# A change to a kernel

A Trainium2 kernel in raw Bass. Each change is traced through the code before it is run; then its result is given, and at the end why.

## The inputs

From the reference program:

~~~python
kernel_name = 'mk_adj_preln_d2_adj_r2_da2dc6'
_drawn_inputs = setup_inputs
def setup_inputs(seed: int=0):
    np.random.seed(seed)
    _w = jnp.asarray
    def _rec_inputs():
        import jax
        import jax.numpy as jnp
        _gk = jax.random.key(seed)
        x = -0.0002037 + 1 * jax.random.normal(jax.random.fold_in(_gk, 1), (5000, 128), jnp.float32)
        _a = jax.random.bernoulli(jax.random.fold_in(_gk, 2), 0.0004, (5000, 5000))
        _a = jnp.logical_or(_a, jnp.swapaxes(_a, -1, -2))
        _a = jnp.logical_or(_a, jnp.eye(5000, dtype=bool))
        _af = _a.astype(jnp.float32)
        adj = _af
        return (x, adj)
    x, adj = _rec_inputs()
    def _L0_gnn_setup():
        import jax, jax.numpy as jnp
        import numpy as np
        N = 5000
        F = 128
        C = 16
        AL = 0.1
        EPS = 1e-12
        key = jax.random.key(seed)
        k1, k2, k3, k4 = jax.random.split(key, 4)
        A = (jax.random.uniform(k1, (N, N)) > 0.99).astype(jnp.float32)
        x = jax.random.normal(k2, (N, F), dtype=jnp.float32)
        h0 = jax.random.normal(k3, (N, F), dtype=jnp.float32)
        labels = jax.random.randint(k4, (N,), 0, C)
        y = jax.nn.one_hot(labels, C, dtype=jnp.float32)
        return {'input': x, 'A': A, 'h0': h0, 'y': y}
    _L0_gnn_all = _L0_gnn_setup()
    _L0_gnn_in = {k: v for k, v in _L0_gnn_all.items() if k in ('h0', 'y')}
    del _L0_gnn_all
    def _L1_gnn_setup():
        import jax, jax.numpy as jnp
        import numpy as np
        N = 5000
        NFEAT = 128
        NHID = 128
        key = jax.random.key(seed)
        k1, k2, k3, k4 = jax.random.split(key, 4)
        x = jax.random.normal(k1, (N, NFEAT), dtype=jnp.float32)
        adj = jax.random.uniform(k2, (N, N), dtype=jnp.float32)
        stdv = 1.0 / np.sqrt(NHID)
        weight = jax.random.uniform(k3, (2 * NFEAT, NHID), dtype=jnp.float32, minval=-stdv, maxval=stdv)
        bias = jax.random.uniform(k4, (NHID,), dtype=jnp.float32, minval=-stdv, maxval=stdv)
        return {'x': x, 'adj': adj, 'weight': weight, 'bias': bias}
    _L1_gnn_all = _L1_gnn_setup()
    _L1_gnn_in = {k: v for k, v in _L1_gnn_all.items() if k in ('weight', 'bias')}
    del _L1_gnn_all
    return {'x': x, 'adj': adj, 'L0_gnn_h0': _L0_gnn_in['h0'], 'L0_gnn_y': _L0_gnn_in['y'], 'L1_gnn_weight': _L1_gnn_in['weight'], 'L1_gnn_bias': _L1_gnn_in['bias']}
def setup_inputs(seed=0):
    import zlib
    import numpy as np
    out = dict(_drawn_inputs(seed))
    spreads = {}
    factors = {'L1_gnn_bias': 3.172}
    for name, (base, spread) in spreads.items():
        noise = np.random.default_rng([zlib.crc32(name.encode()), seed]).standard_normal(out[name].shape)
        drawn = base * np.exp(spread * noise) if base else spread * noise
        out[name] = jnp.asarray(drawn.astype(out[name].dtype))
    for name, factor in factors.items():
        out[name] = (out[name] * factor).astype(out[name].dtype)
    return out
~~~

## The kernel

This version passes the check below. Parts that the changes do not touch are left out, as marked.

~~~python
from contextlib import ExitStack
import concourse.bass as bass
from concourse import mybir
F32 = mybir.dt.float32
F16 = mybir.dt.float16
BF16 = mybir.dt.bfloat16
F8 = mybir.dt.float8e4
U8 = mybir.dt.uint8
U32 = mybir.dt.uint32
I32 = mybir.dt.int32
ALU = mybir.AluOpType
ACT = mybir.ActivationFunctionType
AX = mybir.AxisListType
P = 128
LN_EPS = 1e-5
L1_EPS = 1e-12
ALPHA = 0.1
def binary_path(nc, x, adj, h0, y, weight, bias, out, unfit):
    N, F = x.shape
    C = y.shape[1]
    FULL = N // P
    REST = N - FULL * P
    TILES = FULL + 1
    SIDE = 4
    WIDE = SIDE * P
    STRIPS = TILES // SIDE
    LAST = STRIPS - 1
    CHUNK = 8
    CHUNKS = TILES // CHUNK
    BANKS = 4
    MASKS = 4
    SLOTS = 8
    LAG = 3
    SUM = 2 * F + 1
# ... lines 35 to 40 stand in the diff
    def parts(s):
        return [nodes_of(SIDE * s + a) if isinstance(s, int) else P for a in range(SIDE)]
    def wide(s):
        return sum(parts(s))
    ctx = ExitStack()
    with ctx:
        def sb(name, shape, dt=F32):
            return ctx.enter_context(nc.sbuf_tensor(name, shape, dt))
        def bank(name):
            return ctx.enter_context(nc.psum_tensor(name, [P, WIDE], F32))
        def sem(name):
            return ctx.enter_context(nc.semaphore(name))
        raw = sb("raw", [P, CHUNKS, SIDE, CHUNK * P])
        first = sb("first", [P, TILES, SUM], F16)
        second = sb("second", [P, TILES, 2 * F], F16)
        nodes = sb("nodes", [P, TILES, F])
        kept = sb("kept", [P, TILES, WIDE], F8)
        label_row = sb("label_row", [P, TILES * P], BF16)
        mask = sb("mask", [P, MASKS, WIDE], BF16)
        masked = sb("masked", [P, SLOTS, WIDE], F8)
        sums = sb("sums", [P, SIDE, SUM])
        labels = sb("labels", [P, TILES, C])
# ... lines 63 to 75 stand in the diff
        equal = sb("equal", [P, TILES])
        some_all = sb("some_all", [P, STRIPS, TILES])
# ... lines 78 to 89 stand in the diff
        own, own_t, support_t, partial, result = (spare[:, k * WIDE:(k + 1) * WIDE] for k in range(5))
        inner, outer = (spare[:, k * WIDE:k * WIDE + STRIPS * TILES] for k in (5, 6))
        kept_slots = raw[:, :, :, :].rearrange("p c a f -> p (c a f)").bitcast(F8)
        def kept_slot(k):
            return kept_slots[:, k * TILES * WIDE:(k + 1) * TILES * WIDE].rearrange("p (t i) -> p t i", i=WIDE)
# ... lines 95 to 117 stand in the diff
        joined = sem("joined")
        turned = sem("turned")
        kept_ready = sem("kept_ready")
        mask_made = sem("mask_made")
        masked_ready = sem("masked_ready")
        summed = sem("summed")
        counted = sem("counted")
        sums_copied = sem("sums_copied")
        norm_ready = sem("norm_ready")
# ... lines 127 to 132 stand in the diff
        supported = sem("supported")
        product = sem("product")
        result_ready = sem("result_ready")
        stored = sem("stored")
        pool_counts = sem("pool_counts")
        product_read = sem("product_read")
        added = sem("added")
        passed = {e: sem(f"passed_{e}") for e in ("sp", "pe", "act", "v", "pool")}
# ... lines 141 to 143 left out
        def by_tile(ap):
            return ap[0:FULL * P, :].rearrange("(t p) f -> p t f", p=P)
# ... lines 146 to 151 left out
        def over_strips2(eng, body, after_first=None):
            body(LAST, 0, 0, SIDE - 1)
            if after_first:
                after_first()
            with eng.Fori(0, LAST // KEPT) as r:
                for k in range(KEPT):
                    body(r * KEPT + k, r * KEPT + (k + 1), r, k)
        def first_of(s):
            return isinstance(s, int) and s == 0
# ... lines 161 to 174 left out
            return ap[:, :, :].rearrange("p s t -> p (s t)")
        def chunk_columns(c):
            return c * CHUNK * P, min(N, (c + 1) * CHUNK * P)
# ... lines 178 to 188 stand in the diff
                    sp.dma_start(raw[:, c, 0:full, 0:hi - lo],
                                 adj[bass.ds(s * WIDE, full * P), lo:hi].rearrange("(a p) f -> p a f", p=P)
                                 ).then_inc(raw_in[c], 16)
                    if full < SIDE:
                        sp.dma_start(raw[0:REST, c, full, 0:hi - lo], adj[FULL * P:N, lo:hi]).then_inc(raw_in[c], 16)
# ... lines 194 to 199 stand in the diff
                sp.dma_start(b_all[:, :], bias.rearrange("(o n) -> o n", o=1).to_broadcast([P, F])
                             ).then_inc(w_loaded, 16)
                def strip(s):
                    for c in range(CHUNKS):
                        sp.wait_ge(turned, s * TILES + (c + 1) * CHUNK)
                        if not isinstance(s, int) or s < LAST:
                            load(s + 1, c)
                            sp.wait_ge(kept_ready, s * TILES + (c + 1) * CHUNK)
                            sp.sem_inc(passed["sp"], 1)
                            sp.dma_start(kept_dram[bass.ds(s, 1), :, c * CHUNK:(c + 1) * CHUNK, :]
                                         .rearrange("s p t i -> p (s t) i"),
                                         kept[:, c * CHUNK:(c + 1) * CHUNK, :].bitcast(U8)).then_inc(spilled[c], 16)
# ... lines 212 to 223 left out
                sp.dma_start(out[FULL * P:N, :], result[0:REST, full * F:SIDE * F]).then_inc(stored, 16)
                def again(r, more):
                    for k in range(KEPT):
                        s = r * KEPT + k
                        sp.wait_ge(result_ready, s + 2)
# ... lines 229 to 233 left out
                    again(r, True)
                again(LAST // KEPT - 1, False)
                sp.wait_ge(stored, 16 * (LAST + 2))
# ... lines 237 to 248 stand in the diff
                    c = j // CHUNK
                    if j % CHUNK == 0:
                        pe.wait_ge(raw_in[c], s * 16 + (16 if not isinstance(s, int) or s < LAST else 32))
                    pe.wait_ge(masked_ready, s * TILES + (j + 1))
                    col = (j % CHUNK) * P
                    for a, n in enumerate(parts(s)):
                        last = nc.tensor.transpose(turn_ps[j % BANKS][0:nodes_of(j), a * P:a * P + n],
                                                   raw[0:n, c, a, col:col + nodes_of(j)], ident[0:n, 0:n])
                    last.then_inc(turned, 1)
                def multiply(s, j):
                    pe.wait_ge(masked_ready, s * TILES + (j + 1 + BANKS))
                    if j % SIDE == 0 and isinstance(s, int) and s == 0:
                        pe.wait_ge(split, j // SIDE + 1)
                    if j == 0 and not (isinstance(s, int) and s == 0):
                        pe.wait_ge(sums_copied, s * SIDE)
                    pe.sem_inc(passed["pe"], 1)
                    for a, n in enumerate(parts(s)):
                        last = nc.tensor.matmul(sum_ps[a][0:n, 0:SUM], masked[:, j % SLOTS, a * P:a * P + n],
                                                first[:, j, :], start=j == 0, stop=j == TILES - 1)
                    last.then_inc(summed, 1)
                for j in range(LAG):
                    turn(0, j)
                def strip(s):
                    for j in range(TILES):
                        if j + LAG < TILES:
                            turn(s, j + LAG)
                        elif not isinstance(s, int) or s < LAST:
# ... lines 276 to 321 stand in the diff
                                         ACT.Copy).then_inc(label_rows, 1)
# ... lines 323 to 332 stand in the diff
                        last = nc.scalar.activation(target[0:rows, tiles, 0:F],
                                                    scaled[0:rows, buffer, lo * F:(lo + n) * F]
                                                    .rearrange("p (a f) -> p a f", f=F), ACT.Copy)
                    last.then_inc(high_ready, 1)
# ... lines 337 to 344 stand in the diff
                    for j in range(TILES):
                        if j % CHUNK == 0:
                            act.wait_ge(counted, s * CHUNKS + (j // CHUNK + 1))
                            if not first_of(s):
                                act.wait_ge(spilled[j // CHUNK], s * 16)
                        act.wait_ge(turned, s * TILES + (j + 1))
                        act.sem_inc(passed["act"], 1)
# ... lines 352 to 355 left out
                        if first_of(s):
                            if j % SIDE == 1 and j // SIDE + 2 < STRIPS:
                                k = j // SIDE + 2
                                rectify(k, k % 2, first, k)
# ... lines 360 to 366 stand in the diff
                            if j == 28:
                                rectify(s + (STRIPS - 1), 0, second, s - 1)
                over_strips(act, strip)
                copy_sums(LAST)
                act.wait_ge(varied, STRIPS + 1)
                nc.scalar.activation(spread[:, 0:SIDE], variance[:, 0:SIDE], ACT.Sqrt, bias=eps[:]).then_inc(rooted, 1)
                rectify(2 * STRIPS - 1, 0, second, LAST)
                def strip2(s, q, r, k):
# ... lines 375 to 381 stand in the diff
            def _(v):
                done = [0]
                def link(instruction):
                    done[0] += 1
                    instruction.then_inc(vector_steps, 1)
                    v.wait_ge(vector_steps, done[0])
                v.wait_ge(constants, CONSTANTS)
                v.wait_ge(y_loaded, 32)
                link(nc.vector.tensor_scalar(hot[:, :, :], labels[:, :, :], 1.0, None, ALU.is_equal))
                weighted = scaled[:, :, :].rearrange("p a f -> p (a f)")[:, 0:TILES * C].rearrange("p (t c) -> p t c", c=C)
                link(nc.vector.tensor_tensor(weighted, hot[:, :, :],
# ... lines 393 to 443 stand in the diff
                    step = [0]
                    def link(instruction):
                        step[0] += 1
                        instruction.then_inc(vector_steps, 1)
                        v.wait_ge(vector_steps, (s - 1) * LINKS + (before + step[0]))
                    for j in range(TILES):
                        if j % CHUNK == 0:
                            v.wait_ge(counted, s * CHUNKS + (j // CHUNK + 1))
                        v.wait_ge(kept_ready, s * TILES + (j + 1))
                        v.wait_ge(summed, s * TILES + (j + 1))
# ... lines 454 to 458 left out
                        else:
                            v.sem_inc(passed["v"], 1)
                        r = nodes_of(j)
                        nc.vector.scalar_tensor_tensor(
# ... lines 463 to 483 stand in the diff
                            last = f(*piece)
                        return last
                    def cols(ap, rows, lo, n):
# ... lines 487 to 489 left out
                    v.wait_ge(product, q * 2 + 1)
                    each(lambda rows, tiles, lo, n: nc.vector.tensor_tensor(
                        cols(partial, rows, lo, n), cols(turn_ps[1], rows, lo, n),
                        b_all[0:rows, :].unsqueeze(1).to_broadcast([rows, n, F]), ALU.add)).then_inc(added, 1)
                    v.wait_ge(added, q * 3 + 1)
                    v.wait_ge(product, q * 2 + 2)
# ... lines 496 to 530 left out
            def _(pool):
                constant = [0]
                def known(instruction):
                    constant[0] += 1
                    instruction.then_inc(constants, 1)
# ... lines 536 to 558 stand in the diff
                def link(instruction):
                    done[0] += 1
                    instruction.then_inc(pool_steps, 1)
# ... lines 562 to 575 stand in the diff
                    pool.wait_ge(high_ready, index + 1)
                    pool.sem_inc(passed["pool"], 1)
                    for rows, tiles, lo, n in pieces(s, target is second):
                        last = nc.gpsimd.tensor_tensor(target[0:rows, tiles, F:2 * F],
                                                       buffered(buffer)[0:rows, lo:lo + n, :],
                                                       target[0:rows, tiles, 0:F], ALU.subtract)
                    last.then_inc(split, 1)
# ... lines 583 to 596 stand in the diff
                    cols = slice(c * CHUNK, (c + 1) * CHUNK)
                    nc.gpsimd.tensor_copy(some_all[:, s, cols], some[:, cols]).then_inc(pool_counts, 1)
                    nc.gpsimd.tensor_copy(equal_all[:, s, cols], equal[:, cols]).then_inc(pool_counts, 1)
                    pool.wait_ge(pool_counts, s * (2 * CHUNKS) + 2 * (c + 1))
                    pool.sem_inc(counted, 1)
                def linker(s):
                    step = [0]
# ... lines 604 to 610 stand in the diff
                    pool.wait_ge(norm_ready, s + 1)
                    pool.sem_inc(passed["pool"], 1)
                    tiles = bass.ds(s * SIDE, SIDE)
                    link(nc.gpsimd.tensor_tensor(buffered(1), sums[:, :, 0:F], sums[:, :, F:2 * F], ALU.add))
                    link(nc.gpsimd.tensor_tensor(buffered(1), buffered(1),
                                                 norm[:, :].unsqueeze(2).to_broadcast([P, SIDE, F]), ALU.mult))
                    nc.gpsimd.tensor_tensor(nodes[:, tiles, :], nodes[:, tiles, :], buffered(1),
                                            ALU.add).then_inc(x1_ready, 1)
                def moments_to_variance(s, link):
                    pool.wait_ge(moments, s + 1)
                    pool.sem_inc(passed["pool"], 1)
# ... lines 622 to 660 stand in the diff
                    tiles = bass.ds(s * SIDE, SIDE)
                    nc.gpsimd.tensor_tensor(own.rearrange("p (a f) -> p a f", f=F), second[:, tiles, 0:F], second[:, tiles, F:2 * F],
                                            ALU.add).then_inc(own_joined, 1)
                over_strips2(pool, strip2)
def general_path(nc, x, adj, h0, y, weight, bias, out, guard):
    N, F = x.shape
    C = y.shape[1]
    FULL = N // P
    REST = N - FULL * P
    TILES = FULL + 1
    GROUP = 4
    GROUPS = TILES // GROUP
    SLOTS = 2
# ... lines 674 to 676 left out
    with ctx:
        def sb(name, shape):
            return ctx.enter_context(nc.sbuf_tensor("g_" + name, shape, F32))
        def bank(name):
            return ctx.enter_context(nc.psum_tensor("g_" + name, [P, GROUP * P], F32))
        def sem(name):
            return ctx.enter_context(nc.semaphore("g_" + name))
        raw = sb("raw", [P, N])
        nodes = sb("nodes", [P, TILES, F])
        start = sb("start", [P, TILES, F])
        hidden = sb("hidden", [P, TILES, F])
        labels = sb("labels", [P, TILES, C])
# ... lines 689 to 692 left out
        stats = sb("stats", [P, TILES, 6])
        mean = sb("mean", [P, TILES])
        variance = sb("variance", [P, TILES])
        apart = sb("apart", [P, TILES])
        spread = sb("spread", [P, TILES])
        inverse = sb("inverse", [P, TILES])
        l1_norm = sb("l1_norm", [P, 1])
        l1_inverse = sb("l1_inverse", [P, 1])
        scaled = sb("scaled", [P, F])
        own = sb("own", [P, F])
        own_t = sb("own_t", [F, P])
        support_t = sb("support_t", [F, P])
        w = sb("w", [F, 2, F])
        b_row = sb("b_row", [1, F])
        ones = sb("ones", [P, P])
        ident = sb("ident", [P, P])
        eps = sb("eps", [P, 1])
        adj_ps = [bank(f"adj_ps{i}") for i in range(SLOTS)]
        mask_ps = [bank(f"mask_ps{i}") for i in range(SLOTS)]
        sum_ps = bank("sum_ps")
# ... lines 713 to 715 left out
        constants = sem("constants")
        loaded = sem("loaded")
        raw_loaded = sem("raw_loaded")
        label_turned = sem("label_turned")
# ... lines 720 to 722 left out
        summed = sem("summed")
# ... lines 724 to 730 left out
        product = sem("product")
# ... lines 732 to 738 left out
        def by_tile(ap):
            return ap[0:FULL * P, :].rearrange("(t p) f -> p t f", p=P)
        with nc.Block() as block:
            @block.gpsimd
            def _(pool):
                with guard(pool):
# ... lines 745 to 749 left out
                    nc.gpsimd.affine_select(out=ident[:], in_=ones[:], compare_op=ALU.is_equal, fill=0.0,
                                            base=0, pattern=[[-1, P]], channel_multiplier=1).then_inc(constants, 1)
# ... lines 752 to 769 left out
            def _(pe):
                with guard(pe):
                    pe.wait_ge(constants, 5)
                    pe.wait_ge(loaded, 16 * LOADS)
                    for g in range(GROUPS):
                        if g >= SLOTS:
                            pe.wait_ge(label_copied, g - SLOTS + 1)
                        for b in range(GROUP):
                            k = g * GROUP + b
                            last = nc.tensor.transpose(adj_ps[g % SLOTS][0:C, b * P:b * P + rows(k)],
# ... lines 780 to 848 left out
                            def link(instruction):
                                step[0] += 1
                                instruction.then_inc(vector_steps, 1)
                                v.wait_ge(vector_steps, t * per_tile[0] + (before + step[0]))
# ... lines 853 to 855 left out
                            def link(instruction):
                                step[0] += 1
                                instruction.then_inc(vector_steps, 1)
                                v.wait_ge(vector_steps, before + step[0])
# ... lines 860 to 867 left out
                        def link(instruction):
                            done[0] += 1
                            instruction.then_inc(vector_steps, 1)
                            v.wait_ge(vector_steps, done[0])
# ... lines 872 to 978 left out
~~~

## The check

Each version is built for the chip and then run in the instruction-level simulator with its race detector on. The run must end, and the outputs must be finite and agree with the reference within bounds. A version can fail by a data race, a semaphore race, a deadlock, NaN or inf, wrong values, a read of memory that it has not written, or a refusal by the build. The simulator fills memory that was never written with NaN and refuses most reads of bytes that still belong to an earlier tile.

## Change 1, to the kernel above

~~~diff
--- before.py
+++ after.py
@@ -35,6 +35,8 @@
     SCALE = 4096.0
     OTHER = 2.0 ** -12
     ROUND = 1.5 * 2.0 ** 23
+    X_PIECES = 4
+    PIECE = TILES // X_PIECES
     KEPT = 3
     def nodes_of(t):
         return P if t < FULL else REST
@@ -63,13 +65,14 @@
         hot = sb("hot", [P, TILES, C])
         classes = sb("classes", [P, C])
         label = sb("label", [P, TILES])
-        diagonal = sb("diagonal", [P, 2, WIDE], BF16)
+        label_t = sb("label_t", [TILES, P], BF16)
         stats = sb("stats", [P, TILES, 6])
         mean = sb("mean", [P, TILES])
         variance = sb("variance", [P, TILES])
         apart = sb("apart", [P, TILES])
         spread = sb("spread", [P, TILES])
-        inverse = sb("inverse", [P, TILES])
+        gain = sb("gain", [P, TILES])
+        offset = sb("offset", [P, TILES])
         scaled = sb("scaled", [P, 2, WIDE])
         norm = sb("norm", [P, SIDE])
         some = sb("some", [P, TILES])
@@ -78,12 +81,15 @@
         equal_all = sb("equal_all", [P, STRIPS, TILES])
         ident = sb("ident", [P, P])
         ones = sb("ones", [P, P])
-        ones16 = sb("ones16", [P, P], BF16)
+        tenth = sb("tenth", [P, 1])
+        ident16 = sb("ident16", [TILES, TILES], BF16)
         w = sb("w", [F, 2, F])
         b_all = sb("b_all", [P, F])
         eps = sb("eps", [P, 1])
         bad = sb("bad", [P, 4])
         real = sb("real", [P, 1])
+        def support_bank(q, k):
+            return turn_ps[BANKS - 1] if first_of(q) else sum_ps[k]
         kept_dram = nc.dram_tensor("kept_dram", [STRIPS, P, TILES, WIDE], U8, kind="Internal").ap()
         h0_stage = second[:, :, :].bitcast(F32)
         spare = raw[:, :, :, :].rearrange("p c a f -> p (c a f)")[:, KEPT * TILES * WIDE // 4:]
@@ -95,23 +101,23 @@
         turn_ps = [bank(f"turn_ps{i}") for i in range(BANKS)]
         sum_ps = [bank(f"sum_ps{i}") for i in range(SIDE)]
         constants = sem("constants")
-        CONSTANTS = 15
+        CONSTANTS = 16
         y_loaded = sem("y_loaded")
-        x_loaded = sem("x_loaded")
+        x_loaded = [sem(f"x_loaded{k}") for k in range(X_PIECES)]
         h0_loaded = sem("h0_loaded")
         w_loaded = sem("w_loaded")
         raw_in = [sem(f"raw_in{c}") for c in range(CHUNKS)]
         spilled = [sem(f"spilled{c}") for c in range(CHUNKS)]
         kept_in = [sem(f"kept_in{k}") for k in range(KEPT)]
         labelled = sem("labelled")
-        diagonals = sem("diagonals")
+        label_turned = sem("label_turned")
+        label_turn_copied = sem("label_turn_copied")
         spread_out = sem("spread_out")
         label_rows = sem("label_rows")
         moments = sem("moments")
         varied = sem("varied")
         rooted = sem("rooted")
         inverted = sem("inverted")
-        centred = sem("centred")
         rectified = sem("rectified")
         high_ready = sem("high_ready")
         split = sem("split")
@@ -127,6 +133,7 @@
         x1_ready = sem("x1_ready")
         vector_steps = sem("vector_steps")
         pool_steps = sem("pool_steps")
+        support_cleared = sem("support_cleared")
         own_joined = sem("own_joined")
         own_turned = sem("own_turned")
         operands = sem("operands")
@@ -178,11 +185,14 @@
         with nc.Block() as block:
             @block.sync
             def _(sp):
-                sp.wait_ge(constants, CONSTANTS)
                 sp.dma_start(labels[:, 0:FULL, :], by_tile(y)).then_inc(y_loaded, 16)
+                for k in range(X_PIECES):
+                    lo, hi = k * PIECE, min(FULL, (k + 1) * PIECE)
+                    sp.dma_start(nodes[:, lo:hi, :], x[lo * P:hi * P, :].rearrange("(t p) f -> p t f", p=P)
+                                 ).then_inc(x_loaded[k], 16)
+                sp.wait_ge(constants, 2)
                 sp.dma_start(labels[0:REST, FULL, :], y[FULL * P:N, :]).then_inc(y_loaded, 16)
-                sp.dma_start(nodes[:, 0:FULL, :], by_tile(x)).then_inc(x_loaded, 16)
-                sp.dma_start(nodes[0:REST, FULL, :], x[FULL * P:N, :]).then_inc(x_loaded, 16)
+                sp.dma_start(nodes[0:REST, FULL, :], x[FULL * P:N, :]).then_inc(x_loaded[X_PIECES - 1], 16)
                 def load(s, c):
                     lo, hi = chunk_columns(c)
                     full = sum(n == P for n in parts(s))
@@ -194,6 +204,7 @@
                 for c in range(CHUNKS):
                     load(0, c)
                 hs = h0_stage.rearrange("p t f -> p (t f)").rearrange("p (t f) -> p t f", f=F)
+                sp.wait_ge(constants, CONSTANTS)
                 sp.dma_start(hs[:, 0:FULL, :], by_tile(h0)).then_inc(h0_loaded, 16)
                 sp.dma_start(hs[0:REST, FULL, :], h0[FULL * P:N, :]).then_inc(h0_loaded, 16)
                 sp.dma_start(w[:, :, :], weight.rearrange("(k p) n -> p k n", p=F)).then_inc(w_loaded, 16)
@@ -237,12 +248,18 @@
             @block.tensor
             def _(pe):
                 pe.wait_ge(constants, CONSTANTS)
+                pe.wait_ge(labelled, 1)
+                nc.tensor.transpose(turn_ps[0][0:TILES, 0:P], label[:, :], ident[:, :]).then_inc(label_turned, 1)
+                pe.wait_ge(label_turn_copied, 1)
                 for g in range(STRIPS):
-                    pe.wait_ge(diagonals, g + 1)
                     if g >= SIDE:
                         pe.wait_ge(label_rows, g - SIDE + 1)
-                    nc.tensor.matmul(sum_ps[g % SIDE][:, :], ones16[:, :], diagonal[:, g % 2, :],
-                                     start=True, stop=True).then_inc(spread_out, 1)
+                    for a in range(SIDE):
+                        t = g * SIDE + a
+                        last = nc.tensor.matmul(sum_ps[g % SIDE][:, a * P:(a + 1) * P],
+                                                ident16[:, t:t + 1].to_broadcast([TILES, P]), label_t[:, :],
+                                                start=True, stop=True)
+                    last.then_inc(spread_out, 1)
                 pe.wait_ge(label_rows, STRIPS)
                 pe.sem_inc(summed, SLOTS)
                 def turn(s, j):
@@ -276,46 +293,62 @@
                             turn(s + 1, j + LAG - TILES)
                         multiply(s, j)
                 over_strips(pe, strip, LAST - 1)
-                def strip2(s, q, r, source, support_ps):
+                def turn_own(q):
                     pe.wait_ge(own_joined, q + 1)
+                    pe.sem_inc(passed["pe"], 1)
                     for a in range(SIDE):
                         last = nc.tensor.transpose(turn_ps[0][:, a * P:(a + 1) * P], own[:, a * P:(a + 1) * P], ident[:, :])
                     last.then_inc(own_turned, 1)
+                def multiply_own(q):
+                    pe.wait_ge(operands, q * 2 + 1)
                     if not first_of(q):
-                        pe.wait_ge(kept_in[source], r * 16 + 16)
-                    src = kept if first_of(q) else kept_slot(source)
+                        pe.wait_ge(product_read, q)
                     pe.sem_inc(passed["pe"], 1)
+                    for a in range(SIDE):
+                        last = nc.tensor.matmul(turn_ps[1][:, a * F:(a + 1) * F], own_t[:, a * P:(a + 1) * P],
+                                                w[:, 0, :], start=True, stop=True)
+                    last.then_inc(product, 1)
+                def finish(q):
+                    pe.wait_ge(operands, q * 2 + 2)
+                    pe.sem_inc(passed["pe"], 1)
+                    for a in range(SIDE):
+                        last = nc.tensor.matmul(turn_ps[2][:, a * F:(a + 1) * F], support_t[:, a * P:(a + 1) * P],
+                                                w[:, 1, :], start=True, stop=True)
+                    last.then_inc(product, 1)
+                def strip2(s, q, r, k):
+                    if not first_of(q):
+                        pe.wait_ge(kept_in[k], r * 16 + 16)
+                        pe.sem_inc(passed["pe"], 1)
+                    src = kept if first_of(q) else kept_slot(k)
                     for j in range(TILES):
                         if first_of(q) and j % SIDE == 0:
                             pe.wait_ge(split, STRIPS + j // SIDE + 1)
                         for part in range(2):
-                            last = nc.tensor.matmul(support_ps[:, 0:wide(s)], second[:, j, part * F:(part + 1) * F],
+                            last = nc.tensor.matmul(support_bank(q, k)[:, 0:wide(s)], second[:, j, part * F:(part + 1) * F],
                                                     src[:, j, 0:wide(s)],
                                                     start=j == 0 and part == 0, stop=j == TILES - 1 and part == 1)
-                        if j == CHUNK:
-                            pe.wait_ge(operands, q * 2 + 1)
-                            if not first_of(q):
-                                pe.wait_ge(product_read, q)
-                            for a, n in enumerate(parts(s)):
-                                own_product = nc.tensor.matmul(turn_ps[1][0:n, a * F:(a + 1) * F],
-                                                               own_t[:, a * P:a * P + n], w[:, 0, :],
-                                                               start=True, stop=True)
-                            own_product.then_inc(product, 1)
-                            pe.sem_inc(passed["pe"], 1)
+                        if not first_of(q):
+                            if j == SIDE:
+                                finish(q - 1)
+                            if j == CHUNK:
+                                turn_own(q)
+                            if j == 2 * CHUNK:
+                                multiply_own(q)
                     last.then_inc(supported, 1)
-                    pe.wait_ge(operands, q * 2 + 2)
-                    for a, n in enumerate(parts(s)):
-                        last = nc.tensor.matmul(turn_ps[2][0:n, a * F:(a + 1) * F], support_t[:, a * P:a * P + n],
-                                                w[:, 1, :], start=True, stop=True)
-                    last.then_inc(product, 1)
+                    if first_of(q):
+                        turn_own(q)
+                        multiply_own(q)
                 pe.wait_ge(w_loaded, 32)
-                over_strips2(pe, lambda s, q, r, k: strip2(s, q, r, k, sum_ps[k]))
+                over_strips2(pe, strip2)
+                finish(STRIPS - 1)
                 pe.wait_ge(bad_ready, 1)
                 nc.tensor.matmul(turn_ps[3][0:1, 0:1], bad[:, 3:4], ones[:, 0:1],
                                  start=True, stop=True).then_inc(bad_summed, 1)
             @block.scalar
             def _(act):
                 act.wait_ge(constants, CONSTANTS)
+                act.wait_ge(label_turned, 1)
+                nc.scalar.activation(label_t[:, :], turn_ps[0][0:TILES, 0:P], ACT.Copy).then_inc(label_turn_copied, 1)
                 for g in range(STRIPS):
                     act.wait_ge(spread_out, g + 1)
                     nc.scalar.activation(label_row[:, g * WIDE:(g + 1) * WIDE], sum_ps[g % SIDE][:, :],
@@ -323,10 +356,19 @@
                 act.wait_ge(varied, 1)
                 nc.scalar.activation(spread[:, :], variance[:, :], ACT.Sqrt, bias=eps[:]).then_inc(rooted, 1)
                 def rectify(index, buffer, target, s):
-                    act.wait_ge(centred, index + 1)
+                    if target is first:
+                        act.wait_ge(inverted, 1)
+                        if index >= 2:
+                            act.wait_ge(split, index - 1)
+                    else:
+                        act.wait_ge(inverted, s + 2)
+                        act.wait_ge(split, index)
                     act.sem_inc(passed["act"], 1)
-                    nc.scalar.activation(scaled[:, buffer, :], scaled[:, buffer, :], ACT.Relu,
-                                         scale=SCALE).then_inc(rectified, 1)
+                    for a in range(SIDE):
+                        k = s * SIDE + a if target is first else a
+                        last = nc.scalar.activation(scaled[:, buffer, a * F:(a + 1) * F], nodes[:, s * SIDE + a, :],
+                                                    ACT.Relu, bias=offset[:, k:k + 1], scale=gain[:, k:k + 1])
+                    last.then_inc(rectified, 1)
                     act.wait_ge(rectified, index + 1)
                     act.sem_inc(passed["act"], 1)
                     for rows, tiles, lo, n in pieces(s, target is second):
@@ -337,8 +379,9 @@
                 def copy_sums(s):
                     act.wait_ge(summed, (s + 1) * TILES + SLOTS)
                     act.wait_ge(x1_ready, s + 1)
-                    for a in range(0, 2):
-                        nc.scalar.activation(sums[:, a, :], sum_ps[a][:, 0:SUM], ACT.Copy).then_inc(sums_copied, 1)
+                    act.sem_inc(passed["act"], 1)
+                    for a, n in enumerate(parts(s)):
+                        nc.scalar.activation(sums[0:n, a, :], sum_ps[a][0:n, 0:SUM], ACT.Copy).then_inc(sums_copied, 1)
                 rectify(0, 0, first, 0)
                 rectify(1, 1, first, 1)
                 def strip(s):
@@ -360,7 +403,7 @@
                         else:
                             if j == 2:
                                 copy_sums(s - 1)
-                            if j == 16:
+                            if j == 22:
                                 act.wait_ge(varied, s + 1)
                                 nc.scalar.activation(spread[:, 0:SIDE], variance[:, 0:SIDE], ACT.Sqrt,
                                                      bias=eps[:]).then_inc(rooted, 1)
@@ -375,7 +418,7 @@
                     act.wait_ge(own_turned, q + 1)
                     nc.scalar.activation(own_t[:, :], turn_ps[0][:, :], ACT.Copy, scale=1.0 / SCALE).then_inc(operands, 1)
                     act.wait_ge(supported, q + 1)
-                    nc.scalar.activation(support_t[:, 0:wide(s)], sum_ps[k][:, 0:wide(s)], ACT.Copy,
+                    nc.scalar.activation(support_t[:, 0:wide(s)], support_bank(q, k)[:, 0:wide(s)], ACT.Copy,
                                          scale=1.0 / SCALE).then_inc(operands, 1)
                 over_strips2(act, strip2)
             @block.vector
@@ -393,51 +436,40 @@
                                              classes[:, :].unsqueeze(1).to_broadcast([P, TILES, C]), ALU.mult))
                 nc.vector.reduce_sum(label[:, :], weighted, AX.X).then_inc(labelled, 1)
                 v.wait_ge(labelled, 1)
-                v.wait_ge(x_loaded, 32)
-                for t in range(TILES):
-                    last = nc.vector.bn_stats(stats[:, t, :], nodes[:, t, :])
+                v.sem_inc(masked_ready, BANKS)
+                for k in range(X_PIECES):
+                    v.wait_ge(x_loaded[k], 32 if k == X_PIECES - 1 else 16)
+                    for t in range(k * PIECE, (k + 1) * PIECE):
+                        last = nc.vector.bn_stats(stats[:, t, :], nodes[:, t, :])
                 link(last)
                 combine(nc.vector, link, TILES)
                 nc.vector.tensor_scalar(variance[:, :], variance[:, :], 1.0 / F, None, ALU.mult).then_inc(varied, 1)
+                def invert(link, k):
+                    link(nc.vector.reciprocal(gain[:, 0:k], spread[:, 0:k]))
+                    link(nc.vector.tensor_scalar(gain[:, 0:k], gain[:, 0:k], SCALE, None, ALU.mult))
+                    nc.vector.scalar_tensor_tensor(out=offset[:, 0:k], in0=mean[:, 0:k], scalar=-1.0, in1=gain[:, 0:k],
+                                                   op0=ALU.mult, op1=ALU.mult).then_inc(inverted, 1)
                 v.wait_ge(rooted, 1)
-                link(nc.vector.reciprocal(inverse[:, :], spread[:, :]))
-                def centre(k):
-                    if k >= 2:
-                        v.wait_ge(split, k - 1)
-                    for a in range(SIDE):
-                        t = k * SIDE + a
-                        last = nc.vector.tensor_scalar(scaled[:, k % 2, a * F:(a + 1) * F], nodes[:, t, :],
-                                                       mean[:, t:t + 1], inverse[:, t:t + 1],
-                                                       ALU.subtract, ALU.mult)
-                    last.then_inc(centred, 1)
-                centre(0)
-                centre(1)
-                v.sem_inc(masked_ready, BANKS)
+                invert(link, TILES)
                 before = done[0]
-                LINKS = 2
+                LINKS = 3
                 def make_mask(s, j):
                     nc.vector.tensor_scalar(mask[:, j % MASKS, :], label_row[:, bass.ds(s * WIDE, WIDE)],
                                             label[:, j:j + 1], OTHER, ALU.is_equal, ALU.max).then_inc(mask_made, 1)
-                def copy_sums(s, link):
-                    v.wait_ge(summed, (s + 1) * TILES + SLOTS)
-                    v.wait_ge(x1_ready, s + 1)
-                    for a in range(2, SIDE):
-                        n = parts(s)[a]
-                        nc.vector.tensor_copy(sums[0:n, a, :], sum_ps[a][0:n, 0:SUM]).then_inc(sums_copied, 1)
+                def norms(s, link):
                     v.wait_ge(sums_copied, (s + 1) * SIDE)
-                    link(nc.vector.tensor_scalar(norm[:, :], sums[:, :, SUM - 1], L1_EPS, None, ALU.max))
-                    link(nc.vector.reciprocal(norm[:, :], norm[:, :]))
-                    nc.vector.tensor_scalar(norm[:, :], norm[:, :], (1.0 - ALPHA) / SCALE, None,
-                                            ALU.mult).then_inc(norm_ready, 1)
+                    link(nc.vector.tensor_scalar(norm[:, :], sums[:, :, SUM - 1], L1_EPS, SCALE / (1.0 - ALPHA),
+                                                 ALU.max, ALU.mult))
+                    nc.vector.reciprocal(norm[:, :], norm[:, :]).then_inc(norm_ready, 1)
                 def moments_of(s):
                     v.wait_ge(x1_ready, s + 2)
                     v.sem_inc(passed["v"], 1)
                     for a in range(SIDE):
                         last = nc.vector.bn_stats(stats[:, a, :], nodes[:, s * SIDE + a, :])
                     last.then_inc(moments, 1)
-                def invert(s):
+                def reinvert(s, link):
                     v.wait_ge(rooted, s + 2)
-                    nc.vector.reciprocal(inverse[:, 0:SIDE], spread[:, 0:SIDE]).then_inc(inverted, 1)
+                    invert(link, SIDE)
                 v.wait_ge(label_rows, STRIPS)
                 make_mask(0, 0)
                 def strip(s):
@@ -463,21 +495,18 @@
                             out=masked[0:r, j % SLOTS, 0:wide(s)], in0=turn_ps[j % BANKS][0:r, 0:wide(s)],
                             scalar=1.0, in1=mask[0:r, j % MASKS, 0:wide(s)], op0=ALU.is_equal, op1=ALU.mult,
                             accum_out=equal[0:r, j:j + 1], saturate=False).then_inc(masked_ready, 1)
-                        if first_of(s):
-                            if j % SIDE == 1 and j // SIDE + 2 < STRIPS:
-                                centre(j // SIDE + 2)
-                        else:
-                            if j == 2:
-                                copy_sums(s - 1, link)
-                            if j == 12:
+                        if not first_of(s):
+                            if j == 5:
+                                norms(s - 1, link)
+                            if j == 14:
                                 moments_of(s - 1)
-                            if j == 20:
-                                invert(s - 1)
+                            if j == 25:
+                                reinvert(s - 1, link)
                 over_strips(v, strip)
                 done[0] = before + LINKS * LAST
-                copy_sums(LAST, link)
+                norms(LAST, link)
                 moments_of(LAST)
-                invert(LAST)
+                reinvert(LAST, link)
                 def strip2(s, q, r, k):
                     def each(f):
                         for piece in pieces(s, True):
@@ -536,23 +565,24 @@
                 def then(instruction):
                     known(instruction)
                     pool.wait_ge(constants, constant[0])
+                known(nc.gpsimd.memset(labels[:, FULL, :], 0.0))
                 known(nc.gpsimd.memset(nodes[:, FULL, :], 0.0))
-                known(nc.gpsimd.memset(second[:, FULL, :], 0.0))
-                known(nc.gpsimd.memset(labels[:, FULL, :], 0.0))
-                known(nc.gpsimd.memset(kept[:, FULL, :], 0.0))
+                known(nc.gpsimd.iota(classes[:, :], pattern=[[1, C]], base=0, channel_multiplier=0,
+                                     allow_small_or_imprecise_dtypes=True))
+                known(nc.gpsimd.memset(eps[:, :], LN_EPS))
+                then(nc.gpsimd.memset(ones[:, :], 1.0))
+                then(nc.gpsimd.affine_select(out=ident[:, :], in_=ones[:, :], compare_op=ALU.is_equal, fill=0.0,
+                                             base=0, pattern=[[-1, P]], channel_multiplier=1))
+                known(nc.gpsimd.tensor_copy(ident16[:, :], ident[0:TILES, 0:TILES]))
+                known(nc.gpsimd.memset(tenth[:, :], ALPHA))
                 known(nc.gpsimd.memset(some[:, :], 0.0))
                 known(nc.gpsimd.memset(equal[:, :], 0.0))
-                known(nc.gpsimd.memset(eps[:, :], LN_EPS))
-                known(nc.gpsimd.memset(ones16[:, :], 1.0))
-                known(nc.gpsimd.iota(classes[:, :], pattern=[[1, C]], base=0, channel_multiplier=0,
-                                     allow_small_or_imprecise_dtypes=True))
+                known(nc.gpsimd.memset(kept[:, FULL, :], 0.0))
+                known(nc.gpsimd.memset(second[:, FULL, :], 0.0))
                 then(nc.gpsimd.memset(real[:, :], 0.0))
                 known(nc.gpsimd.memset(real[0:REST, :], 1.0))
                 then(nc.gpsimd.memset(first[:, 0:FULL, SUM - 1], 1.0))
                 known(nc.gpsimd.tensor_copy(first[:, FULL, SUM - 1:SUM], real[:, :]))
-                then(nc.gpsimd.memset(ones[:, :], 1.0))
-                known(nc.gpsimd.affine_select(out=ident[:, :], in_=ones[:, :], compare_op=ALU.is_equal, fill=0.0,
-                                              base=0, pattern=[[-1, P]], channel_multiplier=1))
                 assert constant[0] == CONSTANTS
                 pool.wait_ge(constants, CONSTANTS)
                 done = [0]
@@ -562,14 +592,7 @@
                     pool.wait_ge(pool_steps, done[0])
                 pool.sem_inc(counted, CHUNKS)
                 pool.sem_inc(x1_ready, 1)
-                pool.wait_ge(labelled, 1)
-                for g in range(STRIPS):
-                    if g >= 2:
-                        pool.wait_ge(spread_out, g - 1)
-                    nc.gpsimd.tensor_tensor(diagonal[:, g % 2, :].rearrange("p (a q) -> p a q", q=P),
-                                            ident[:, :].unsqueeze(1).to_broadcast([P, SIDE, P]),
-                                            label[:, g * SIDE:(g + 1) * SIDE].unsqueeze(2).to_broadcast([P, SIDE, P]),
-                                            ALU.mult).then_inc(diagonals, 1)
+                stage = h0_stage.rearrange("p t f -> p (t f)").rearrange("p (t f) -> p t f", f=F)
                 def buffered(buffer):
                     return scaled[:, buffer, :].rearrange("p (a f) -> p a f", f=F)
                 def split_low(index, buffer, target, s):
@@ -583,14 +606,14 @@
                 for k in range(STRIPS):
                     split_low(k, k % 2, first, k)
                 pool.wait_ge(h0_loaded, 32)
-                stage = h0_stage.rearrange("p t f -> p (t f)").rearrange("p (t f) -> p t f", f=F)
-                for k in range(STRIPS):
-                    tiles = slice(k * SIDE, (k + 1) * SIDE)
-                    link(nc.gpsimd.tensor_scalar(stage[:, tiles, :], stage[:, tiles, :], ALPHA, None, ALU.mult))
-                    link(nc.gpsimd.tensor_tensor(nodes[:, tiles, :], nodes[:, tiles, :], stage[:, tiles, :], ALU.add))
-                link(nc.gpsimd.memset(second[:, FULL, :], 0.0))
                 before = done[0]
-                LINKS = 10
+                STARTED = 2
+                LINKS = 11
+                def add_start(s, link):
+                    tiles = bass.ds(s * SIDE, SIDE)
+                    link(nc.gpsimd.tensor_tensor(buffered(1), stage[:, tiles, :],
+                                                 tenth[:, :].unsqueeze(1).to_broadcast([P, SIDE, F]), ALU.mult))
+                    link(nc.gpsimd.tensor_tensor(nodes[:, tiles, :], nodes[:, tiles, :], buffered(1), ALU.add))
                 def put_counts(s, c):
                     pool.wait_ge(masked_ready, s * TILES + ((c + 1) * CHUNK + BANKS))
                     pool.sem_inc(passed["pool"], 1)
@@ -604,7 +627,10 @@
                     def link(instruction):
                         step[0] += 1
                         instruction.then_inc(pool_steps, 1)
-                        pool.wait_ge(pool_steps, s * LINKS + (before + step[0]))
+                        if first_of(s):
+                            pool.wait_ge(pool_steps, before + step[0])
+                        else:
+                            pool.wait_ge(pool_steps, (s - 1) * LINKS + (before + STARTED + step[0]))
                         pool.sem_inc(passed["pool"], 1)
                     return link
                 def residual(s, link):
@@ -622,39 +648,31 @@
                     combine(nc.gpsimd, link, SIDE)
                     nc.gpsimd.tensor_scalar(variance[:, 0:SIDE], variance[:, 0:SIDE], 1.0 / F, None,
                                             ALU.mult).then_inc(varied, 1)
-                def centre(s, link):
-                    pool.wait_ge(inverted, s + 1)
-                    pool.wait_ge(x1_ready, s + 2)
-                    pool.sem_inc(passed["pool"], 1)
-                    link(nc.gpsimd.tensor_tensor(buffered(0), nodes[:, bass.ds(s * SIDE, SIDE), :],
-                                                 mean[:, 0:SIDE].unsqueeze(2).to_broadcast([P, SIDE, F]), ALU.subtract))
-                    nc.gpsimd.tensor_tensor(buffered(0), buffered(0),
-                                            inverse[:, 0:SIDE].unsqueeze(2).to_broadcast([P, SIDE, F]),
-                                            ALU.mult).then_inc(centred, 1)
                 def strip(s):
-                    if first_of(s):
-                        for c in range(CHUNKS):
-                            put_counts(s, c)
-                        return
-                    link = linker(s - 1)
-                    residual(s - 1, link)
+                    link = linker(s)
                     put_counts(s, 0)
-                    moments_to_variance(s - 1, link)
+                    if not first_of(s):
+                        residual(s - 1, link)
                     put_counts(s, 1)
-                    centre(s - 1, link)
+                    if not first_of(s):
+                        moments_to_variance(s - 1, link)
                     put_counts(s, 2)
-                    split_low(s + (STRIPS - 1), 0, second, s - 1)
+                    add_start(s, link)
                     put_counts(s, 3)
+                    if not first_of(s):
+                        split_low(s + (STRIPS - 1), 0, second, s - 1)
                     put_counts(s, 4)
                 over_strips(pool, strip)
-                link = linker(LAST)
+                link = linker(STRIPS)
                 residual(LAST, link)
                 moments_to_variance(LAST, link)
-                centre(LAST, link)
                 split_low(2 * STRIPS - 1, 0, second, LAST)
                 def strip2(s, q, r, k):
                     if first_of(q):
                         pool.wait_ge(split, 2 * STRIPS)
+                        pool.sem_inc(passed["pool"], 1)
+                        nc.gpsimd.memset(support_t[:, wide(LAST):WIDE], 0.0).then_inc(support_cleared, 1)
+                        pool.wait_ge(support_cleared, 1)
                     else:
                         pool.wait_ge(own_turned, q)
                     pool.sem_inc(passed["pool"], 1)
~~~

### Trace

1. The diff in order.
- Constants: `X_PIECES = 4`, `PIECE = 10`. SBUF: `diagonal`, `ones16`, `inverse` go; `label_t`, `gain`, `offset`, `tenth`, `ident16` come. `support_bank` selects `turn_ps[3]` for q=0.
- Semaphores: `x_loaded` becomes four; `label_turned`, `label_turn_copied`, `support_cleared` are new; `diagonals`, `centred` go; `CONSTANTS = 16`.
- SP: y and x load before the constants; h0 waits for all 16.
- PE: the label row is made by a transpose and broadcast matmuls; strip2 becomes `turn_own`, `multiply_own`, `finish`.
- ACT: normalises inside `rectify`, copies all four sums, moves Sqrt to j=22.
- Vector: `invert`, `norms`, `reinvert`.
- Pool: constants reordered, `add_start` per strip, `centre` gone, tail of `support_t` cleared.

2. Numbers: N=5000, FULL=39, REST=8, TILES=40, STRIPS=10, LAST=9, wide(LAST)=392. SBUF shrinks (2048+256+160 bytes go; 256+160+160+4+80 come). Net four more semaphores.

3. Constants. In order: labels 1, nodes 2, classes 3, eps 4, ones 5, ident 6, ident16 7, tenth 8, some 9, equal 10, kept 11, second 12, real 13, real rows 14, first 15, first tail 16. This meets the assert. Can SP's tail loads pass a memset? `sp.wait_ge(constants, 2)` covers exactly labels and nodes tile 39, and the Trainium skill's PSUM page calls the GpSimd queue strict FIFO. The earlier loads touch tiles 0..38 only. `ident16` reads `ident` after the `then` wait.

4. x pieces: 0:10, 10:20, 20:30, 30:39. Piece 3 shares its semaphore with the tail load and is awaited at 32, the full count of both. The others wait for 16.

5. Label row. `label` [128,40] transposes into `turn_ps[0][0:40,0:128]`; ACT copies it to bf16 (0..15, exact), and PE waits `label_turn_copied`. For g=0, a=0, the stationary operand is `ident16[:, 0:1]` broadcast to [40,128], the moving one `label_t` [40,128], so every output row is label row t. K=40, both bf16, fp32 PSUM output: legal shapes. Can start=True on four column blocks of one bank spoil data? Each is a whole group, and the skill's PSUM page says the flag clears bits, not data. Reuse of `sum_ps[0]` at g=4 waits `label_rows` 1. The later turn into `turn_ps[0]` follows the copy wait.

6. First normalisation. gain = SCALE/spread, offset = -mean*gain, so Relu(x*gain+offset) is the old SCALE*relu((x-mean)/spread). Both links wait, and `inverted` becomes 1. `rectify(2)` waits `split` 1, which frees buffer 0 from index 0; `rectify(9)` waits 8. `weighted`, which lies in `scaled`, was consumed before `inverted`. Column k runs 0..39 for `first` and 0..3 later.

7. Does `add_start(0)` overwrite nodes that ACT still needs for `first`? Pool runs all ten `split_low` calls first; the tenth waits `high_ready` 10, after every such read. bn_stats was earlier still. This closes.

8. h0 staged in `second`. Each f32 stage tile is 512 bytes, exactly one tile of `second`. `add_start(s)` reads it in strip s; ACT writes tile group s in strip s+1. Read is before write, through residual, moments, varied, rooted, inverted. Is the removed second memset of tile 39 needed? h0 writes rows 0..7 only; rows 8..127 keep the zero of constant 12, and `add_start` no longer writes the stage.

9. Pool links. The old 10 was residual 2, combine 7, centre 1. New strips have 2+7+2=11, strip 0 has 2. Strip 1 waits before+2+step; strip 9 starts from before+2+88; after the loop `linker(10)` starts from before+101, which equals 2+9*11. `buffered(1)` is rewritten by `add_start` only after `moments`, hence after the residual's unlinked last read.

10. Vector links: norms 1 plus invert 2 = 3; the loop ends at before+27, as `done[0]` sets. norm = 1/(max*SCALE/0.9), the old 0.9/SCALE/max. Overwriting `sums` or `norm` is held by ACT's `x1_ready` wait, which reaches Vector through `sums_copied`. Four ACT increments per strip match `s * SIDE`. Tail rows of `sums` for LAST keep strip 8's finite values.

11. Does strip s, say s=5, deadlock? ACT copies sums at j=2; PE's multiply(5,0) waits for 20. Vector norms at j=5; Pool counts chunk 0 after Vector j=7, then residual. Vector j=14 waits `x1_ready` 6, given by that residual. Pool passes chunk 1 after j=15 and makes variance; ACT j=22 waits `varied` 6; Vector j=25 waits `rooted` 6; ACT j=28 waits `inverted` 6 and `split` 14, the count after strip 4's split. Pool's chunk 3 needs Vector j=31, after ACT j=28, and its `split_low` needs only ACT. Each wait points back.

12. Reuse of `gain` and `spread`: the next Sqrt follows `rectify` on ACT, which waited `rectified`, and Vector rewrites gain only after `rooted`. `mean` is rewritten by Pool only after later `moments`, after Vector's read.

13. strip2, q=0: support goes to `turn_ps[3]` while `sum_ps` is still being copied. Its last turn, j=39, was read by ACT (`kept_ready`) and Vector (`masked_ready` 404), and PE's last multiply waited for 404. j=36 waits `split` 20. The bank conflict closes. `sum_ps[0..2]` are written from q=1, after that wait.

14. q=0 tail: `support_t` columns 392:512 are cleared by Pool and waited on, then own is joined; ACT and PE follow `own_joined`. `finish(0)` thus reads written bytes. The region of `raw` is free, since split 20 implies all turns.

15. q=1: j=4 `finish(0)` waits operands 2; j=8 `turn_own(1)` (`turn_ps[0]` freed by operands 1); j=16 `multiply_own(1)` waits operands 3 and `product_read` 1. Product counts are 1,2,3,4 in Vector's order. For `finish(1)` in strip 2, `turn_ps[2]` needs Vector's q=0 read; PE already waited `product_read` 1. The increment line of `product_read` is not printed. `support_t` is reread before the `supported` that lets ACT overwrite it; `own_t` is reread before the next `own_turned`.

16. Can SP starve? Strip 4 needs slot 0's second load, which needs `result_ready` for q=1, from `finish(1)` in strip 2. The final `finish(9)` follows the loop. Slot reads precede their finish, so reloads are ordered.

17. Weighing: no printed line gives a fault. The riskiest new access is `finish` writing `turn_ps[2]` a strip late; `pe.wait_ge(product_read, q)` in `multiply_own` closes it. The remaining doubt lies in unprinted lines and the zero-step stationary operand, on whose stride the skill states only a range for fast weight load that includes zero. The forecast is a pass.

Verdict before the run: it passes the check (chance of passing: 81 in 100).

### Result

The version passed the check.

## Why change 1 passed

A near version failed with a data race:

~~~text
PsumBankConflict: PSUM bank conflict (core 0): Activation READ(sum_ps3) and the earlier PE WRITE(sum_ps3) both use PSUM bank 7, partitions 0-31, and nothing orders them: the earlier instruction is PE instruction #3248 and engine Activation is only synchronized with PE instructions through #3241.
Prior Instruction I-2244 :  PE Matmult out=[dt.float32@sum_ps3_set:[[512, 128], [1, 392]]] in=[dt.float8e4@kept_set+1536:[[20480, 128], [1, 392]], dt.float16@second_set+768:[[10240, 128], [1, 128]]] start_tensor_calc=False stop_tensor_calc=False tile_size=(128, 128) tile_position=(0, 0) 
[cut]
~~~

From that version to this one:

~~~diff
--- before.py
+++ after.py
@@ -89,4 +89,6 @@
         bad = sb("bad", [P, 4])
         real = sb("real", [P, 1])
+        def support_bank(q, k):
+            return turn_ps[BANKS - 1] if first_of(q) else sum_ps[k]
         kept_dram = nc.dram_tensor("kept_dram", [STRIPS, P, TILES, WIDE], U8, kind="Internal").ap()
         h0_stage = second[:, :, :].bitcast(F32)
@@ -323,5 +325,5 @@
                             pe.wait_ge(split, STRIPS + j // SIDE + 1)
                         for part in range(2):
-                            last = nc.tensor.matmul(sum_ps[k][:, 0:wide(s)], second[:, j, part * F:(part + 1) * F],
+                            last = nc.tensor.matmul(support_bank(q, k)[:, 0:wide(s)], second[:, j, part * F:(part + 1) * F],
                                                     src[:, j, 0:wide(s)],
                                                     start=j == 0 and part == 0, stop=j == TILES - 1 and part == 1)
@@ -417,5 +419,5 @@
                     nc.scalar.activation(own_t[:, :], turn_ps[0][:, :], ACT.Copy, scale=1.0 / SCALE).then_inc(operands, 1)
                     act.wait_ge(supported, q + 1)
-                    nc.scalar.activation(support_t[:, 0:wide(s)], sum_ps[k][:, 0:wide(s)], ACT.Copy,
+                    nc.scalar.activation(support_t[:, 0:wide(s)], support_bank(q, k)[:, 0:wide(s)], ACT.Copy,
                                          scale=1.0 / SCALE).then_inc(operands, 1)
                 over_strips2(act, strip2)
~~~

The place most easily broken is the first trip of `strip2`. There q=0 and s=LAST, k=`SIDE - 1`=3, so `sum_ps[k]` is `sum_ps[3]`, bank 7. That bank still holds strip LAST's result, which ACT reads in `copy_sums(LAST)`. The change moved `turn_own(0)`, with its `own_joined` wait, behind the q=0 loop, so PE reaches the support matmuls without it. The remaining wait at j=0 is `pe.wait_ge(split, STRIPS + j // SIDE + 1)`, value 11, which is met by an early split and says nothing about LAST's copy.

The near version's message shows the result: Activation's read of `sum_ps3` against PE's `Matmult` writing `sum_ps3` with 392 columns from `kept` and `second`, the q=0 product, with nothing ordering them.

`return turn_ps[BANKS - 1] if first_of(q) else sum_ps[k]` sends that product to `turn_ps[3]`, and ACT reads it back through the same function. The last turn there, j=39, is consumed before Vector's increment to 404, for which PE's last `multiply` waits. From q=1, `sum_ps[0]` is written only after j=36 of q=0 waited `split` 20, which follows ACT's copy. The rule, no two engines unordered on one bank and quadrant, is in the message and the Trainium skill's PSUM page.

The trace in hindsight. The forecast was right. Step 13 decided it: it named the q=0 write against the pending copy and closed it with `turn_ps[3]` and `split` 20, the counts being right. Step 15 rested partly on an unprinted line, the increment of `product_read`, and said so. The pass settles for the simulator and build the doubts step 17 left: the unprinted lines, that increment among them, and the zero-step operand `ident16[:, t:t + 1].to_broadcast([TILES, P])`. Neither is settled for the chip: not run.

To carry over. When a change moves a wait behind matmuls it used to precede, list which engine still reads each PSUM bank those matmuls write, and find the remaining wait that orders that read first.
